# A change to a kernel

A Trainium2 kernel in raw Bass. Each change is traced through the code before it is run; then its result is given, and at the end why.

## The inputs

The reference program's inputs, by name, type and shape:

~~~text
L0_attn_x: float32 [32, 256, 128]
L0_attn_ln_w: float32 [128]
L0_attn_ln_b: float32 [128]
L0_attn_wq: float32 [16, 128, 8]
L0_attn_wk: float32 [16, 128, 8]
L0_attn_wv: float32 [16, 128, 8]
L0_attn_wo: float32 [128, 128]
L0_ffn_W: float32 [128, 128]
L0_ffn_b: float32 [128]
L0_ffn_lora_down: float32 [4, 100]
L0_ffn_lora_up: float32 [50, 4]
L0_ffn_down_aux: float32 [100, 128]
L0_ffn_up_aux: float32 [128, 50]
~~~

## The kernel

This version passes the check below. Parts that the changes do not touch are left out, as marked.

~~~python
from contextlib import ExitStack
import concourse.bass as bass
from concourse import mybir
F32 = mybir.dt.float32
BF16 = mybir.dt.bfloat16
ALU = mybir.AluOpType
ACT = mybir.ActivationFunctionType
AX = mybir.AxisListType
P = 128
BATCHES, SEQ, D = 32, 256, 128
HEADS = 16
HD = D // HEADS
NB = SEQ // P
PARTS = 3
PART_ROWS = PARTS * HD
SPLIT_ROWS = PARTS * PART_ROWS
MAX_PARTS = 2
SCORE_ROWS = SPLIT_ROWS + MAX_PARTS
GROUP = 4
GROUPS = HEADS // GROUP
HALF = HEADS // 2
HALVES = HEADS // HALF
VW = P // GROUP
SUB = VW // 2
VBLOCK = VW + SUB
PW = SEQ + P
EPS = 1e-5
SCALE = float(HD) ** -0.5
RING = 4
STEP_FROM, LOOP_FROM, LOOP_TO, STEP_TO = 2, 8, 28, 29
RANK, DDIM, UDIM = 4, 100, 50
NORMS = 3
Q_SCALE = 2.0 ** -72
RUN = 3
FIRST_XR = 2
Q_MASK = [2.0 ** 70, 2.0 ** -5, 2.0 ** -80]
K_MASK = [0.0, -(2.0 ** -94), -(2.0 ** -19)]
K_AFTER = -(2.0 ** 56)
UNITS = 12
SCORE_BANKS = 3
SCORE_BANK = [0, 1, 2] * 4 + [0, 1, 2, 1]
def last_in_bank(h):
    g = h - 1
    while SCORE_BANK[g % HEADS] != SCORE_BANK[h]:
        g -= 1
    return g
def head(slot):
    return slot // HALF * HALF + 2 * (slot % GROUP) + slot % HALF // GROUP
class Iteration:
    def __init__(self, eng, base, u, cache):
        self.eng, self.base, self.u, self.cache = eng, base, u, cache
        self.static = isinstance(base, int)
    def runs(self, offset):
        return not self.static or 0 <= self.base + self.u + offset < BATCHES
    def follows(self, offset):
        return self.runs(offset) and (not self.static or self.base + self.u + offset > 0)
    def batch(self, offset):
        return self.base + (self.u + offset)
    def ring(self, offset):
        return ((self.base if self.static else LOOP_FROM) + self.u + offset) % RING
    def done(self, offset, per=1, extra=0):
        c = self.u + offset + 1
        if self.static:
            return per * min(max(0, self.base + c), BATCHES + extra)
        if (c, per) not in self.cache:
            self.cache[c, per] = self.eng.snap((self.base + c) * per if per > 1 else self.base + c)
        return self.cache[c, per]
    def parity(self, offset):
        return ((self.base if self.static else LOOP_FROM) + self.u + offset) % 2
def iterate(eng, first, step, last):
    first(Iteration(eng, 0, 0, {}))
    for it in range(STEP_FROM, LOOP_FROM):
        step(Iteration(eng, it, 0, {}))
    with eng.Fori(LOOP_FROM, LOOP_TO - RING + 1, RING) as base:
        cache = {}
        for u in range(RING):
            step(Iteration(eng, base, u, cache))
    for it in range(LOOP_TO, STEP_TO):
        step(Iteration(eng, it, 0, {}))
    last(Iteration(eng, 0, 0, {}))
def build(nc, x, ln_w, ln_b, wq, wk, wv, wo, w_t, bias, down_t, up_t, down_aux, up_aux_t, out):
    with ExitStack() as ctx:
        def sb(name, shape, dt=F32):
            return ctx.enter_context(nc.sbuf_tensor(name, shape, dt))
        def sem(name):
            return ctx.enter_context(nc.semaphore(name))
        def sems(name, n):
            return [sem(f"{name}{i}") for i in range(n)]
        def bank(name):
            return ctx.enter_context(nc.psum_tensor(name, [P, 512], F32))
        max_bank = [bank(f"max_bank{i}") for i in range(2)]
        score_bank = [bank(f"score_bank{i}") for i in range(SCORE_BANKS)]
        pv_bank = bank("pv_bank")
        bank6 = bank("bank6")
        bank7 = bank("bank7")
# ... lines 96 to 122 left out
        v_ext = [sb(f"v_ext{i}", [P, NB, HEADS, VBLOCK]) for i in range(RING)]
# ... lines 124 to 130 left out
        pv_s = [sb(f"pv_s{i}", [P, SEQ]) for i in range(HALVES)]
# ... lines 132 to 139 left out
        q_rows = [nc.dram_tensor(f"q_rows{i}", [(PART_ROWS + MAX_PARTS) * HEADS, SEQ], BF16).ap() for i in range(2)]
        k_rows = [nc.dram_tensor(f"k_rows{i}", [(2 * PARTS - 1) * P, SEQ], BF16).ap() for i in range(2)]
# ... lines 142 to 158 left out
        s_v, s_vx = sem("v_in_bank6"), sem("v_ext_ready")
# ... lines 160 to 165 left out
        s_pv, s_pvs = sems("pv_in_bank_group", GROUPS), sems("pv_copied_half", HALVES)
# ... lines 167 to 178 left out
        N_CONST = 7
        N_MASKS = 4 + 2 * RUN
        EXPAND = 16 * 2 * PARTS
        STORES = 16 * 2
        MAX_ROWS = 16 * MAX_PARTS
        s_passed = {e: sem(f"waits_passed_{e}") for e in ("sp", "pool", "dve")}
        def alone(eng, name):
            eng.sem_inc(s_passed[name], 1)
        block = ctx.enter_context(nc.Block())
        def rows(dram, batch):
            return dram[bass.ds(batch, 1), :, :].rearrange("o (n p) d -> p (o n) d", p=P)
        Z_AT, F_AT = -6, -7
        def norms(it, o):
            return not it.static or 0 <= it.base + o < BATCHES - F_AT
        def turns(it, o):
            return it.done(o, 1, -F_AT)
        def columns(it, o):
            parts = [k for k, offset in enumerate((o, o + Z_AT, o + F_AT)) if it.runs(offset)]
            return slice(NB * parts[0], NB * parts[-1] + NB)
        def first_use(it, offset):
            return it.static and 0 <= it.base + offset < RING
        @block.sync
        def _(sp):
            def load_weights():
                for tile, dram in weights:
                    sp.dma_start(tile[:, :], dram[:, :]).then_inc(s_w, 16)
            def store_zero_rows():
                sp.wait_ge(s_zero, 1)
                for rows_of in q_rows:
                    sp.dma_start(rows_of[PARTS * P:, :], zero_rows[:, :]).then_inc(s_zero, 16)
            def load_xa(it, o):
                sp.wait_ge(s_xhat, it.done(o - RING))
                sp.wait_ge(s_xa, it.done(o - 1, 16))
                sp.dma_start(xa[it.ring(o)][:, :, :], rows(x, it.batch(o))).then_inc(s_xa, 16)
            def load_xr(it, o):
                used, landed = it.done(o - 2), it.done(o - 1, 16)
                sp.wait_ge(s_z, used)
                alone(sp, "sp")
                sp.wait_ge(s_xr, landed)
                sp.dma_start(xr[it.parity(o)][:, :, :], rows(x, it.batch(o))).then_inc(s_xr, 16)
            def store_parts(it, o):
                if it.static:
                    sp.wait_ge(s_expand[0], it.done(o - 2, EXPAND))
                    sp.wait_ge(s_expand[1], it.done(o - 2, EXPAND))
                p3 = it.done(o)
                alone(sp, "sp")
                sp.wait_ge(s_p3, p3)
                q, k = q_rows[it.parity(o)], k_rows[it.parity(o)]
                for dram, which, first, n, stored in ((q, 0, 0, PARTS, s_q_stored), (k, 1, 0, PARTS, s_stored),
                                                      (k, 1, PARTS, PARTS - 1, s_stored)):
                    sp.dma_start(dram[first * P:(first + n) * P, :].rearrange("(i p) s -> p i s", p=P),
                                 parts[:, 0:n, which, :]).then_inc(stored, 16)
            def expand(it, o):
                if it.static:
                    sp.wait_ge(s_zero, 33)
                    if first_use(it, o):
                        sp.wait_ge(s_slot[it.base + o], 2)
                sp.wait_ge(s_score[HEADS - 1], it.done(o - RING))
                alone(sp, "sp")
                sp.wait_ge(s_expand[0], it.done(o - 1, EXPAND))
# ... lines 239 to 256 left out
            def store_first_queries():
                sp.wait_ge(s_p3q, 1)
                sp.dma_start(q_rows[0][0:PARTS * P, :].rearrange("(i p) s -> p i s", p=P), parts[:, 0:PARTS, 0, :])\
                    .then_inc(s_q_stored, 16)
            def expand_first_queries(half):
                if half == 0:
                    sp.wait_ge(s_zero, 33)
                    sp.wait_ge(s_slot[0], 2)
                    sp.wait_ge(s_q_stored, 16)
                heads = slice(half * HALF, half * HALF + HALF)
                q = q_rows[0].rearrange("(r h) s -> r h s", h=HEADS)
                for turn in range(PARTS):
                    a, n = turn * PART_ROWS, PART_ROWS + (MAX_PARTS if turn == PARTS - 1 else 0)
                    sp.dma_start(qx[0][a:a + n, heads, :], q[0:n, heads, :]).then_inc(s_expand[half], 16)
            def expand_first_keys_turn():
                sp.wait_ge(s_stored, STORES)
                a = (PARTS - 1) * PART_ROWS
                k = k_rows[0].rearrange("(r h) s -> r h s", h=HEADS)
                sp.dma_start(kx[0][a:a + PART_ROWS, 0:HALF, :], k[(PARTS - 1) * HD:(PARTS - 1) * HD + PART_ROWS, 0:HALF, :])\
                    .then_inc(s_expand[0], 16)
            def load_max_rows(it, o):
                sp.wait_ge(s_mT, it.done(o))
                for part in range(MAX_PARTS):
                    sp.dma_start(qx[it.ring(o)][SPLIT_ROWS + part:SPLIT_ROWS + part + 1, :, :],
                                 mT[part * HEADS:(part + 1) * HEADS, :]).then_inc(s_mrow, 16)
            def store_y(it, o):
                made, landed = it.done(o), it.done(o - 1, 16)
                sp.wait_ge(s_st, landed)
                alone(sp, "sp")
                sp.wait_ge(s_y, made)
                sp.dma_start(rows(out, it.batch(o)), y[it.parity(o)][:, :, :]).then_inc(s_st, 16)
# ... lines 288 to 306 left out
            def step(it):
                if it.runs(-4) and not (it.static and it.base - 4 < FIRST_XR):
                    load_xr(it, -4)
                if it.runs(0):
                    expand(it, 0)
                if it.follows(4):
                    load_xa(it, 4)
                if it.runs(-7):
                    store_y(it, -7)
                if it.runs(-1):
                    load_max_rows(it, -1)
                if it.runs(1):
                    store_parts(it, 1)
# ... lines 320 to 346 left out
            iterate(sp, first, step, last)
            sp.wait_ge(s_st, 16 * BATCHES)
        @block.gpsimd
        def _(pool):
# ... lines 351 to 371 left out
            def start_masks():
                pool.memset(mask_q[:, :], 0.0).then_inc(s_mask_made, 1)
                pool.memset(mask_k[:, :], K_AFTER).then_inc(s_mask_made, 1)
                pool.wait_ge(s_mask_made, 2)
                pool.affine_select(out=mask_k[:, :], in_=mask_k[:, :], compare_op=ALU.is_ge, fill=0.0,
                                   base=RUN * SCORE_ROWS, pattern=[[1, P]], channel_multiplier=-RUN).then_inc(s_mask_made, 1)
            def fill_v(slot):
                pool.memset(v_ext[slot][:, :, :, :], 0.0).then_inc(s_vfill, 1)
                pool.wait_ge(s_vfill, 2 * slot + 1)
                pool.memset(v_ext[slot][:, :, :, SUB + HD:SUB + HD + 1], 1.0).then_inc(s_vfill, 1)
            def rstd(it, o):
                p = it.parity(o)
# ... lines 384 to 395 left out
            def normalize(to, source, p, first, signal):
                for n in range(NB):
                    ins = pool.tensor_scalar(to[:, n, :], source[:, n, :], mv[p][:, first + n, 0:1],
                                             rs[p][:, first + n:first + n + 1], ALU.subtract, ALU.mult)
                ins.then_inc(signal, 1)
            def normalize_x(it, o):
                pool.wait_ge(s_rs, turns(it, o))
                if it.static:
                    pool.wait_ge(s_xT, it.done(o - 1))
                if not it.static:
                    alone(pool, "pool")
                normalize(xhat, xa[it.ring(o)], it.parity(o), 0, s_xhat)
            def split_maxima(it, o):
                m = rowmax[it.parity(o)]
                pool.wait_ge(s_mread[UNITS - 1], it.done(o))
                if it.static:
                    pool.wait_ge(s_pad, 1)
                    pool.wait_ge(s_mTp, it.done(o - 1))
                if not it.static:
                    alone(pool, "pool")
                pool.tensor_copy(max_parts[:, :, 0, :], m[:, :, :]).then_inc(s_mp1, 1)
                pool.wait_ge(s_mp1, it.done(o))
                pool.tensor_tensor(max_parts[:, :, 1, :], m[:, :, :], max_parts[:, :, 0, :], ALU.subtract).then_inc(s_mp2, 1)
            def third_parts(it, o):
                pool.wait_ge(s_p2, it.done(o))
                pool.tensor_tensor(parts[:, 2, :, :], rest[:, :, :], parts[:, 1, :, :], ALU.subtract).then_inc(s_p3, 1)
            def mask(it, o, group):
                pool.wait_ge(s_exp[GROUP * group + GROUP - 1], it.done(o))
                if not it.static:
                    alone(pool, "pool")
                t = probs[:, GROUP * group:GROUP * group + GROUP, :].rearrange("p h (c s) -> p (h c) s", s=SEQ)[:, :, 0:P]
                pool.affine_select(out=t, in_=t, compare_op=ALU.is_ge, fill=0.0, base=0,
                                   pattern=[[0, GROUP * NB], [1, P]], channel_multiplier=-1)\
                    .then_inc(s_mask[group], 1)
            def last_rstd(nth, o, of_f):
                k, turn = (2, o - F_AT) if of_f else (1, o - Z_AT)
                p, c = turn % 2, slice(k * NB, k * NB + NB)
                pool.wait_ge(s_lmv, nth)
                pool.tensor_scalar(ve[:, c], mv[p][:, c, 1:2].rearrange("p n o -> p (n o)"), EPS, None, ALU.add)\
                    .then_inc(s_lve, 1)
                pool.wait_ge(s_lve, nth)
                pool.tensor_tensor(rs[p][:, c], ve[:, c], power[:, c], ALU.pow).then_inc(s_lrs, 1)
            def mask_last_heads(first, n):
                pool.wait_ge(s_exp[first + n - 1], BATCHES)
                t = probs[:, first:first + n, :].rearrange("p h (c s) -> p (h c) s", s=SEQ)[:, :, 0:P]
                pool.affine_select(out=t, in_=t, compare_op=ALU.is_ge, fill=0.0, base=0,
                                   pattern=[[0, n * NB], [1, P]], channel_multiplier=-1)\
                    .then_inc(s_mask[GROUPS - 1], 1)
# ... lines 444 to 474 left out
            def step(it):
                if it.runs(-1):
                    mask(it, -1, 3)
                if it.runs(0):
                    mask(it, 0, 0)
                    mask(it, 0, 1)
                if it.runs(1):
                    split_maxima(it, 1)
                if it.runs(3):
                    third_parts(it, 3)
                if norms(it, 4):
                    rstd(it, 4)
                if it.runs(4):
                    normalize_x(it, 4)
                if it.runs(0):
                    mask(it, 0, 2)
# ... lines 491 to 512 left out
                last_rstd(3, 30, True)
                last_rstd(4, 31, False)
                last_rstd(5, 31, True)
            iterate(pool, first, step, last)
        @block.scalar
        def _(act):
            def exp(it, o, h):
                act.wait_ge(s_score[h], it.done(o))
                if h % GROUP == 0 and (it.static or h in (8,)):
                    act.wait_ge(s_pv[h // GROUP], it.done(o - 1))
                act.activation(probs[:, h, 0:PW], score_bank[SCORE_BANK[h]][:, 0:PW], ACT.Exp, scale=SCALE / Q_SCALE)\
                    .then_inc(s_exp[h], 1)
            def copy_maxT(it, o):
                act.wait_ge(s_mTp, it.done(o))
                if it.static:
                    act.wait_ge(s_mrow, it.done(o - 1, MAX_ROWS))
                act.activation(mT[:, :], bank6[:, :].bitcast(BF16)[0:MAX_PARTS * HEADS, 0:SEQ], ACT.Copy)\
                    .then_inc(s_mT, 1)
            def copy_pv(it, o, half):
                act.wait_ge(s_pv[2 * half + 1], it.done(o))
                if it.static:
                    act.wait_ge(s_ot[half], it.done(o - 1))
                act.activation(pv_s[half][:, :], pv_bank[:, 0:SEQ], ACT.Copy).then_inc(s_pvs[half], 1)
            def first_parts(it, o):
                act.wait_ge(s_qk, it.done(o))
                act.wait_ge(s_q_stored, it.done(o - 1, 16))
                act.wait_ge(s_stored, it.done(o - 1, STORES))
                act.activation(parts[:, 0, :, :], bank6[:, :].rearrange("p (a s) -> p a s", a=2), ACT.Copy)\
                    .then_inc(s_p1, 1)
            def second_parts(it, o):
                act.wait_ge(s_rest, it.done(o))
                act.activation(parts[:, 1, :, :], rest[:, :, :], ACT.Copy).then_inc(s_p2, 1)
            def first_parts_half(which):
                act.wait_ge((s_q0, s_qk)[which], 1)
                act.activation(parts[:, 0, which, :], (score_bank[0], bank6)[which][:, 0:SEQ], ACT.Copy)\
                    .then_inc((s_p1q, s_p1)[which], 1)
            def second_parts_half(which):
                act.wait_ge((s_restq, s_rest)[which], 1)
                act.activation(parts[:, 1, which, :], rest[:, which, :], ACT.Copy).then_inc((s_p2q, s_p2)[which], 1)
            def store_first_keys():
                act.wait_ge(s_p3, 1)
                for first, n in ((0, PARTS), (PARTS, PARTS - 1)):
                    act.dma_start(k_rows[0][first * P:(first + n) * P, :].rearrange("(i p) s -> p i s", p=P),
                                  parts[:, 0:n, 1, :]).then_inc(s_stored, 16)
            def expand_first_keys(half):
                if half == 0:
                    act.wait_ge(s_slot[0], 2)
                    act.wait_ge(s_stored, STORES)
                heads = slice(half * HALF, half * HALF + HALF)
                k = k_rows[0].rearrange("(r h) s -> r h s", h=HEADS)
                for turn in range(PARTS - (half == 0)):
                    a = turn * PART_ROWS
                    act.dma_start(kx[0][a:a + PART_ROWS, heads, :], k[turn * HD:turn * HD + PART_ROWS, heads, :])\
                        .then_inc(s_expand[half], 16)
            def fill_queries(slot):
                act.wait_ge(s_mask_made, N_MASKS)
                act.activation(qx[slot][64:P, :, :].rearrange("p h (n s) -> p (h n) s", s=P),
                               mask_q[64:P, :].rearrange("p (o s) -> p o s", o=1).to_broadcast([64, HEADS * NB, P]),
                               ACT.Copy).then_inc(s_slot[slot], 1)
            def fill_keys(slot):
                act.wait_ge(s_mask_made, N_MASKS)
                act.activation(kx[slot][64:P, :, :].rearrange("p h (n s) -> p (h n) s", s=P),
                               mask_k[64:P, :].rearrange("p (o s) -> p o s", o=1).to_broadcast([64, HEADS * NB, P]),
                               ACT.Copy).then_inc(s_slot[slot], 1)
            def copy_v(it, o):
                act.wait_ge(s_v, it.done(o))
                if it.static:
                    act.wait_ge(s_vfill, 2 * min(RING, it.base + o + 1))
                    act.wait_ge(s_pv[GROUPS - 1], it.done(o - RING))
                act.activation(v_ext[it.ring(o)][:, :, :, SUB:SUB + HD],
                               bank7[:, 0:SEQ].rearrange("p (n h e) -> p n h e", n=NB, h=HEADS), ACT.Copy)\
                    .then_inc(s_vx, 1)
            def scale_yT(it, o):
                act.wait_ge(s_xT, it.done(o))
                if it.static:
                    act.wait_ge(s_w1, N_W1)
                    act.wait_ge(s_v, it.done(o - 1))
                act.activation(yT[:, :], bank6[:, 0:SEQ], ACT.Identity, bias=lnb_s[:, :], scale=lnw_s[:, :])\
                    .then_inc(s_yT, 1)
            def copy_attnT(it, o):
                act.wait_ge(s_aT, it.done(o))
                if it.static:
                    act.wait_ge(s_wo, it.done(o - 1))
                act.activation(attnT[:, :], bank7[:, 0:SEQ], ACT.Copy).then_inc(s_aTs, 1)
            def copy_zT(it, o):
                act.wait_ge(s_zT, it.done(o))
                if it.static:
                    act.wait_ge(s_ff, it.done(o - 1))
                act.activation(zT[:, :], bank6[:, 0:SEQ], ACT.Copy).then_inc(s_zTs, 1)
            def normalize_f(it, o, *made):
                act.wait_ge(*(made or (s_rs, turns(it, o - F_AT))))
                act.wait_ge(s_st, it.done(o - 2, 16))
                r = rs[it.parity(o - F_AT)]
                for n in range(NB):
                    ins = act.activation(y[it.parity(o)][:, n, :], f[it.parity(o)][:, n, :], ACT.Copy,
                                         scale=r[:, 2 * NB + n:2 * NB + n + 1])
                ins.then_inc(s_y, 1)
            def first(at):
# ... lines 611 to 648 left out
                exp(at, 0, 13)
                copy_pv(at, 0, 0)
                exp(at, 0, 14)
                scale_yT(at, 4)
# ... lines 653 to 662 left out
                exp(at, 1, 8)
                copy_pv(at, 0, 1)
                second_parts(at, 4)
                exp(at, 1, 9)
                exp(at, 1, 10)
                copy_v(at, 4)
                copy_maxT(at, 2)
                exp(at, 1, 11)
                exp(at, 1, 12)
                exp(at, 1, 13)
                scale_yT(at, 5)
                exp(at, 1, 14)
                copy_pv(at, 1, 0)
                exp(at, 1, 15)
                exp(at, 2, 0)
                copy_attnT(at, 0)
                exp(at, 2, 1)
                exp(at, 2, 2)
                exp(at, 2, 3)
                copy_zT(at, 0)
                exp(at, 2, 4)
                exp(at, 2, 5)
                exp(at, 2, 6)
                exp(at, 2, 7)
                first_parts(at, 5)
                exp(at, 2, 8)
                second_parts(at, 5)
                copy_v(at, 5)
                copy_pv(at, 1, 1)
                copy_maxT(at, 3)
                exp(at, 2, 9)
                exp(at, 2, 10)
            def step(it):
                if it.runs(0):
                    exp(it, 0, 11)
                    exp(it, 0, 12)
                    exp(it, 0, 13)
                    copy_pv(it, 0, 0)
                    exp(it, 0, 14)
                    exp(it, 0, 15)
                if it.runs(1):
                    exp(it, 1, 0)
                if it.runs(-1):
                    copy_attnT(it, -1)
                if it.runs(1):
                    exp(it, 1, 1)
                    exp(it, 1, 2)
                    exp(it, 1, 3)
                if it.runs(4):
                    scale_yT(it, 4)
                if it.runs(1):
                    exp(it, 1, 4)
                    exp(it, 1, 5)
                if it.runs(-1):
                    copy_zT(it, -1)
                if it.runs(1):
                    exp(it, 1, 6)
                    exp(it, 1, 7)
                if it.runs(4):
                    first_parts(it, 4)
                if it.runs(1):
                    exp(it, 1, 8)
                if it.runs(4):
                    second_parts(it, 4)
                if it.runs(0):
                    copy_pv(it, 0, 1)
                if it.runs(4):
                    copy_v(it, 4)
                if it.runs(2):
                    copy_maxT(it, 2)
                if it.runs(1):
                    exp(it, 1, 9)
                if it.runs(-3):
                    normalize_f(it, -3)
                if it.runs(1):
                    exp(it, 1, 10)
            def last(at):
                exp(at, 29, 11)
                copy_attnT(at, 28)
                exp(at, 29, 12)
                exp(at, 29, 13)
                exp(at, 29, 14)
                exp(at, 30, 0)
                exp(at, 29, 15)
                exp(at, 30, 1)
                exp(at, 30, 2)
                exp(at, 30, 3)
                copy_pv(at, 29, 0)
                exp(at, 30, 4)
                exp(at, 30, 5)
# ... lines 753 to 758 left out
                exp(at, 30, 11)
                copy_pv(at, 29, 1)
                copy_maxT(at, 31)
                exp(at, 30, 12)
# ... lines 763 to 765 left out
                exp(at, 30, 15)
                copy_pv(at, 30, 0)
                copy_attnT(at, 29)
                exp(at, 31, 0)
# ... lines 770 to 800 left out
        def _(dve):
# ... lines 802 to 808 left out
            def low_rank(stage):
                dve.wait_ge(s_low, stage + 1)
                if stage == 0:
                    dve.tensor_copy(bias_t[:, :], pv_bank[:, 0:D])
                    dve.tensor_copy(low1[:, :], pv_bank[0:RANK, D:2 * D]).then_inc(s_lowc, 1)
                elif stage == 1:
                    dve.tensor_copy(low2[:, :], pv_bank[0:UDIM, 0:D]).then_inc(s_lowc, 1)
                elif stage == 2:
                    dve.wait_ge(s_w, N_W)
                    dve.tensor_tensor(wd_s[:, :], pv_bank[:, 0:D], w_raw[:, :], ALU.add).then_inc(s_lowc, 1)
                    dve.wait_ge(s_const, N_CONST)
                    dve.wait_ge(s_lowc, 3)
                    dve.tensor_tensor(wi_s[:, :], wd_s[:, :], ident[:, :], ALU.add).then_inc(s_lowc, 1)
                elif stage == 3:
                    dve.tensor_copy(bias_s[:, :], pv_bank[:, D:2 * D])
                    dve.tensor_copy(wc_s[:, :], pv_bank[:, 0:D]).then_inc(s_lowc, 1)
                else:
                    dve.tensor_copy(wf_s[:, :], pv_bank[:, 0:D]).then_inc(s_lowc, 1)
            def scale_wq():
                dve.wait_ge(s_w1, N_W1)
                dve.tensor_scalar(wq_t[:, :], wq_s[:, :], Q_SCALE, None, ALU.mult).then_inc(s_wqt, 1)
            def fill_queries(slot):
                dve.wait_ge(s_mask_made, N_MASKS)
                dve.tensor_copy(qx[slot][64:P, :, :].rearrange("p h (n s) -> p (h n) s", s=P),
                                mask_q[64:P, :].rearrange("p (o s) -> p o s", o=1).to_broadcast([64, HEADS * NB, P]))\
                    .then_inc(s_slot[slot], 1)
            def fill_keys(slot):
                dve.wait_ge(s_mask_made, N_MASKS)
                dve.tensor_copy(kx[slot][64:P, :, :].rearrange("p h (n s) -> p (h n) s", s=P),
                                mask_k[64:P, :].rearrange("p (o s) -> p o s", o=1).to_broadcast([64, HEADS * NB, P]))\
                    .then_inc(s_slot[slot], 1)
            def normalize_x(it, o):
                dve.wait_ge(s_rs, turns(it, o))
                dve.wait_ge(s_xT, it.done(o - 1))
                p = it.parity(o)
                for n in range(NB):
                    ins = dve.tensor_scalar(xhat[:, n, :], xa[it.ring(o)][:, n, :], mv[p][:, n, 0:1], rs[p][:, n:n + 1],
                                            ALU.subtract, ALU.mult)
                ins.then_inc(s_xhat, 1)
            def copy_attnT(it, o):
                dve.wait_ge(s_aT, it.done(o))
                dve.wait_ge(s_wo, it.done(o - 1))
                dve.tensor_copy(attnT[:, :], bank7[:, 0:SEQ]).then_inc(s_aTs, 1)
            def copy_zT(it, o):
                dve.wait_ge(s_zT, it.done(o))
                dve.wait_ge(s_ff, it.done(o - 1))
                dve.tensor_copy(zT[:, :], bank6[:, 0:SEQ]).then_inc(s_zTs, 1)
            def normalize_f(it, o, *made):
                dve.wait_ge(*(made or (s_rs, turns(it, o - F_AT))))
                dve.wait_ge(s_y, it.done(o - 1))
                dve.wait_ge(s_st, it.done(o - 2, 16))
                r = rs[it.parity(o - F_AT)]
                for n in range(NB):
                    ins = dve.tensor_scalar(y[it.parity(o)][:, n, :], f[it.parity(o)][:, n, :], r[:, 2 * NB + n:2 * NB + n + 1], None,
                                            ALU.mult)
                ins.then_inc(s_y, 1)
            def norm_stats(it, o):
                if it.static:
                    dve.wait_ge(s_mv, turns(it, o - 1))
                for k, (offset, loaded, per) in enumerate(((o, s_xa, 16), (o + Z_AT, s_z, 1), (o + F_AT, s_f, 1))):
                    if it.runs(offset):
                        source = (xa[it.ring(offset)], z, f[it.parity(offset)])[k]
                        dve.wait_ge(loaded, it.done(offset, per))
                        for n in range(NB):
                            ins = dve.bn_stats(st[:, k * NB + n, :], source[:, n, :])
                ins.then_inc(s_stat, 1)
# ... lines 875 to 887 left out
            def last_norm(nth, o, of_f):
# ... lines 889 to 891 left out
                dve.wait_ge(ready, o + 1)
                dve.wait_ge(s_mv, BATCHES - F_AT - 3)
                if nth > 1:
                    dve.wait_ge(s_lmv, nth - 1)
                for n in range(NB):
                    ins = dve.bn_stats(st[:, k * NB + n, :], source[:, n, :])
                ins.then_inc(s_lstat, 1)
                dve.wait_ge(s_rs, BATCHES - F_AT - 3)
                dve.wait_ge(s_f, BATCHES - 2)
                dve.wait_ge(s_y, turn - 2 + F_AT + 1)
                dve.wait_ge(s_lstat, nth)
# ... lines 903 to 905 left out
            def row_max(it, o, unit):
                quad, kind = unit // 3, unit % 3
                dve.wait_ge(s_mscore[unit], it.done(o))
                if it.static and unit == 0:
                    dve.wait_ge(s_mp2, it.done(o - 2))
                m, b = rowmax[it.parity(o)], max_bank[unit % 2]
                if kind == 0:
                    to, of = m[:, 0, quad * GROUP:quad * GROUP + GROUP], b[:, :].rearrange("p (h s) -> p h s", s=P)
                else:
                    h = quad * GROUP + 2 * (kind - 1)
                    to, of = m[:, 1, h:h + 2], b[:, :].rearrange("p (h s) -> p h s", s=SEQ)
                dve.tensor_reduce(to, of, AX.X, ALU.max).then_inc(s_mread[unit], 1)
            def second_rest(it, o):
                dve.wait_ge(s_p1, it.done(o))
                if it.static:
                    dve.wait_ge(s_p3, it.done(o - 1))
                dve.tensor_tensor(rest[:, :, :], bank6[:, :].rearrange("p (a s) -> p a s", a=2),
                                  parts[:, 0, :, :], ALU.subtract).then_inc(s_rest, 1)
            def pvT(bank):
                return bank[:, 0:SEQ].rearrange("p (n c w) -> p n c w", n=NB, c=HALF)
            def reciprocals(it, o, half, bank=bank7):
                dve.wait_ge(s_ot[half], it.done(o))
                dve.reciprocal(rden[half][:, :, :], pvT(bank)[:, :, :, HD]).then_inc(s_rden[half], 1)
            def divide(it, o, half, bank=bank7):
                dve.wait_ge(s_rden[half], it.done(o))
                if it.static:
                    dve.wait_ge(s_aT, it.done(o - 1))
                if not it.static:
                    alone(dve, "dve")
                dve.tensor_tensor(attn[:, :, half * HALF * HD:(half + 1) * HALF * HD].rearrange("p n (c e) -> p n c e", c=HALF),
                                  pvT(bank)[:, :, :, 0:HD],
                                  rden[half][:, :, :].rearrange("p n (c o) -> p n c o", o=1).to_broadcast([P, NB, HALF, HD]),
                                  ALU.mult).then_inc(s_norm[half], 1)
            def rest_half(which):
                dve.wait_ge((s_p1q, s_p1)[which], 1)
                dve.tensor_tensor(rest[:, which, :], (score_bank[0], bank6)[which][:, 0:SEQ], parts[:, 0, which, :], ALU.subtract)\
                    .then_inc((s_restq, s_rest)[which], 1)
            def third_parts_half(which):
                dve.wait_ge((s_p2q, s_p2)[which], 1)
                dve.tensor_tensor(parts[:, 2, which, :], rest[:, which, :], parts[:, 1, which, :], ALU.subtract)\
                    .then_inc((s_p3q, s_p3)[which], 1)
            def residual(it, o):
                dve.wait_ge(s_wo, it.done(o))
                dve.wait_ge(s_xr, it.done(o, 16))
                if it.static:
                    dve.wait_ge(s_zT, it.done(o - 1))
                dve.scalar_tensor_tensor(out=z[:, :, :], in0=xr[it.parity(o)][:, :, :], scalar=2.0,
                                         in1=bank7[:, 0:SEQ].rearrange("p (n d) -> p n d", n=NB),
                                         op0=ALU.mult, op1=ALU.add).then_inc(s_z, 1)
            def scale_ff(it, o, bank=bank7, made=()):
                dve.wait_ge(s_ff, it.done(o))
                dve.wait_ge(*(made or (s_rs, turns(it, o - Z_AT))))
                if it.static:
                    dve.wait_ge(s_y, it.done(o - 2))
# ... lines 960 to 1058 left out
            def step(it):
                if norms(it, 4):
                    norm_stats(it, 4)
                    norm_aggregate(it, 4)
                if it.runs(-1):
                    reciprocals(it, -1, 1)
                if it.runs(2):
                    row_max(it, 2, 0)
                    row_max(it, 2, 1)
                if it.runs(-1):
                    divide(it, -1, 1)
                if it.runs(2):
                    row_max(it, 2, 2)
                    row_max(it, 2, 3)
                if it.runs(-2):
                    scale_ff(it, -2)
                if it.runs(2):
                    row_max(it, 2, 4)
                    row_max(it, 2, 5)
                    row_max(it, 2, 6)
                if it.runs(-1):
                    residual(it, -1)
                if it.runs(2):
                    row_max(it, 2, 7)
                    row_max(it, 2, 8)
                if it.runs(0):
                    reciprocals(it, 0, 0)
                if it.runs(2):
                    row_max(it, 2, 9)
                    row_max(it, 2, 10)
                if it.runs(0):
                    divide(it, 0, 0)
                if it.runs(2):
                    row_max(it, 2, 11)
                if it.runs(4):
                    second_rest(it, 4)
# ... lines 1095 to 1146 left out
        def _(pe):
            def low_rank(stage):
# ... lines 1149 to 1156 left out
                elif stage == 2:
                    pe.wait_ge(s_lowc, 2)
                    ins = pe.matmul(pv_bank[:, 0:D], low2[:, :], uaux_s[:, :], start=True, stop=True)
                elif stage == 3:
                    pe.wait_ge(s_lowc, 4)
                    pe.matmul(pv_bank[:, D:2 * D], bias_t[:, :], center[:, :], start=True, stop=True)
                    ins = pe.matmul(pv_bank[:, 0:D], wi_s[:, :], center[:, :], start=True, stop=True)
                else:
                    pe.wait_ge(s_lowc, 5)
                    ins = pe.matmul(pv_bank[:, 0:D], wc_s[:, :], center[:, :], start=True, stop=True)
                ins.then_inc(s_low, 1)
            def bank_free(it, *users):
                for signal, offset in users:
                    if it.runs(offset):
                        pe.wait_ge(signal, it.done(offset))
                        return
            def max_scores(it, o, unit):
                q, k = qx[it.ring(o)], kx[it.ring(o)]
                quad, kind = unit // 3, unit % 3
                if unit % (UNITS // HALVES) == 0:
                    pe.wait_ge(s_expand[unit // (UNITS // HALVES)], it.done(o, EXPAND))
                pe.wait_ge(s_mread[(unit - 2) % UNITS], it.done(o if unit >= 2 else o - 1))
                b = max_bank[unit % 2]
                if kind == 0:
                    for g in range(GROUP):
                        h = quad * GROUP + g
                        ins = pe.matmul(b[:, g * P:g * P + P], q[:, h, 0:P], k[:, h, 0:P], start=True, stop=True)
                else:
                    for g in range(2):
                        h = quad * GROUP + 2 * (kind - 1) + g
                        pe.matmul(b[:, g * SEQ:g * SEQ + P], q[:, h, P:SEQ], k[:, h, P:SEQ], start=True, stop=True)
                        ins = pe.matmul(b[:, g * SEQ + P:g * SEQ + SEQ], q[0:SCORE_ROWS, h, P:SEQ],
                                        k[0:SCORE_ROWS, h, 0:P], start=True, stop=True)
                ins.then_inc(s_mscore[unit], 1)
            def scores(it, o, h):
                q, k, i = qx[it.ring(o)], kx[it.ring(o)], head(h)
                if h == 0:
                    pe.wait_ge(s_mrow, it.done(o, MAX_ROWS))
                last = last_in_bank(h)
                if it.static or h > 0:
                    pe.wait_ge(s_exp[last % HEADS], it.done(o if last >= 0 else o - 1))
                b = score_bank[SCORE_BANK[h]]
                pe.matmul(b[:, 0:SEQ], k[0:SCORE_ROWS, i, 0:P], q[0:SCORE_ROWS, i, :], start=True, stop=True)
                pe.matmul(b[:, SEQ:PW], k[0:SCORE_ROWS, i, P:SEQ], q[0:SCORE_ROWS, i, P:SEQ],
                          start=True, stop=True).then_inc(s_score[h], 1)
            def pv(it, o, group):
                r, sub = it.ring(o), group % 2
                pe.wait_ge(s_mask[group], it.done(o))
                if it.static:
                    if it.base + o == 0:
                        pe.wait_ge(s_lowc, 6)
                    if group == 0:
                        pe.wait_ge(s_vx, it.done(o))
                    if sub == 0:
                        pe.wait_ge(s_pvs[1 - group // 2], it.done(o - 1 + group // 2))
                window = slice(0, VW) if sub else slice(SUB, SUB + VW)
                for n in range(NB):
                    for g in range(GROUP):
                        h = GROUP * group + g
                        ins = pe.matmul(pv_bank[VW * g:VW * g + VW, n * P:SEQ], v_ext[r][:, n, head(h), window],
                                        probs[:, h, 0:SEQ] if n == 0 else probs[:, h, SEQ:PW],
                                        start=(n == 0 and sub == 0), stop=(n == NB - 1 and sub == 1),
                                        skip_group_check=True)
                ins.then_inc(s_pv[group], 1)
            def transpose2(to, source, signal):
                for n in range(NB):
                    ins = pe.transpose(to[:, n * P:n * P + P], source(n), ident[:, :])
                ins.then_inc(signal, 1)
            def linear(to, source, weight, signal):
                for n in range(NB):
                    ins = pe.matmul(to[:, n * D:n * D + D], source[:, n * P:n * P + P], weight[:, :],
                                    start=True, stop=True)
                ins.then_inc(signal, 1)
            def pv_last_heads(first, n):
                pe.wait_ge(s_mask[GROUPS - 1], BATCHES + (first + n == HEADS))
                window = slice(0, VW)
                for b in range(NB):
                    for h in range(first, first + n):
                        g = h % GROUP
                        ins = pe.matmul(pv_bank[VW * g:VW * g + VW, b * P:SEQ], v_ext[(BATCHES - 1) % RING][:, b, head(h), window],
                                        probs[:, h, 0:SEQ] if b == 0 else probs[:, h, SEQ:PW],
                                        start=False, stop=b == NB - 1, skip_group_check=True)
                if first + n == HEADS:
                    ins.then_inc(s_pv[GROUPS - 1], 1)
            def pv_transpose(it, o, half, bank=bank7):
                if it.static or half in ():
                    pe.wait_ge(s_pvs[half], it.done(o))
                transpose2(bank, lambda n: pv_s[half][:, n * P:n * P + P], s_ot[half])
            def attn_transpose(it, o):
                if it.static:
                    pe.wait_ge(s_norm[0], it.done(o))
                if it.static:
                    pe.wait_ge(s_norm[1], it.done(o))
                transpose2(bank7, lambda n: attn[:, n, :], s_aT)
            def project(it, o):
                pe.wait_ge(s_aTs, it.done(o))
                linear(bank7, attnT, wo_s, s_wo)
            def z_transpose(it, o):
                if it.static:
                    pe.wait_ge(s_z, it.done(o))
                transpose2(bank6, lambda n: z[:, n, :], s_zT)
            def feed_forward(it, o, bank=bank7):
                if it.static:
                    pe.wait_ge(s_zTs, it.done(o))
                linear(bank, zT, wf_s, s_ff)
            def keep_busy(n):
                for _ in range(n):
                    pe.matmul(score_bank[1][:, :], ident_b[:, :],
                              ident_b[:, :].rearrange("p (o s) -> p o s", o=1).to_broadcast([P, GROUP, P]),
                              start=True, stop=True)
            def x_transpose(it, o):
                pe.wait_ge(s_xhat, it.done(o))
                transpose2(bank6, lambda n: xhat[:, n, :], s_xT)
            def queries_keys(it, o):
                if it.static:
                    pe.wait_ge(s_wqt, 1)
                if it.static:
                    pe.wait_ge(s_yT, it.done(o))
                pe.matmul(bank6[:, 0:SEQ], wq_t[:, :], yT[:, :], start=True, stop=True)
                pe.matmul(bank6[:, SEQ:2 * SEQ], wk_s[:, :], yT[:, :], start=True, stop=True).then_inc(s_qk, 1)
            def first_queries():
                pe.wait_ge(s_wqt, 1)
                pe.wait_ge(s_yT, 1)
                pe.matmul(score_bank[0][:, 0:SEQ], wq_t[:, :], yT[:, :], start=True, stop=True).then_inc(s_q0, 1)
            def first_keys():
                pe.wait_ge(s_yT, 1)
                pe.matmul(bank6[:, 0:SEQ], wk_s[:, :], yT[:, :], start=True, stop=True).then_inc(s_qk, 1)
            def values(it, o):
                if it.static:
                    pe.wait_ge(s_w, N_W)
                    pe.wait_ge(s_yT, it.done(o))
                linear(bank7, yT, wv_s, s_v)
            def max_transpose(it, o):
                pe.wait_ge(s_mp2, it.done(o))
                for n in range(NB):
                    ins = pe.transpose(bank6[:, :].bitcast(BF16)[:, n * P:n * P + P], mpart[:, n, :], ident_b[:, :])
                ins.then_inc(s_mTp, 1)
            def first(at):
# ... lines 1295 to 1307 left out
                queries_keys(at, 1)
                pe.wait_ge(s_vx, at.done(0))
                values(at, 1)
                keep_busy(14)
# ... lines 1312 to 1324 left out
                max_scores(at, 0, 5)
                pe.wait_ge(s_vx, at.done(1))
                values(at, 2)
                max_scores(at, 0, 6)
# ... lines 1329 to 1370 left out
                scores(at, 0, 10)
                pe.wait_ge(s_vx, at.done(2))
                values(at, 3)
                scores(at, 0, 11)
# ... lines 1375 to 1389 left out
                max_scores(at, 2, 5)
                pe.wait_ge(s_vx, at.done(3))
                pv_transpose(at, 0, 0)
                max_scores(at, 2, 6)
# ... lines 1394 to 1422 left out
                scores(at, 1, 13)
                pe.wait_ge(s_vx, at.done(4))
                pv_transpose(at, 0, 1)
                max_scores(at, 3, 2)
# ... lines 1427 to 1430 left out
                max_scores(at, 3, 4)
                pv(at, 1, 1)
                max_scores(at, 3, 5)
                scores(at, 1, 15)
# ... lines 1435 to 1442 left out
                pe.wait_ge(s_aTs, at.done(0))
                project(at, 0)
                max_scores(at, 3, 8)
                scores(at, 2, 4)
                max_scores(at, 3, 9)
                pe.wait_ge(s_yT, at.done(5))
                z_transpose(at, 0)
                pe.wait_ge(s_z, at.done(0))
                pv_transpose(at, 1, 0)
                scores(at, 2, 5)
                scores(at, 2, 6)
                max_scores(at, 3, 10)
                pe.wait_ge(s_zTs, at.done(0))
                queries_keys(at, 5)
                scores(at, 2, 7)
                max_scores(at, 3, 11)
                scores(at, 2, 8)
            def step(it):
                if it.runs(-1):
                    pv(it, -1, 2)
                    pv(it, -1, 3)
                if it.runs(3):
                    if it.static:
                        bank_free(it, (s_norm[0], -1), (s_z, -2), (s_aTs, -2), (s_f, -3), (s_norm[1], -2), (s_vx, 2))
                    else:
                        pe.wait_ge(s_norm[0], it.done(-1))
                    values(it, 3)
                if it.runs(0):
                    scores(it, 0, 9)
                    scores(it, 0, 10)
                if it.runs(1):
                    if it.static:
                        bank_free(it, (s_rest, 3), (s_zTs, -2), (s_yT, 3), (s_mT, 0))
                    else:
                        pe.wait_ge(s_rest, it.done(3))
                    max_transpose(it, 1)
                if it.runs(0):
                    scores(it, 0, 11)
                if it.runs(2):
                    max_scores(it, 2, 0)
                    max_scores(it, 2, 1)
                if it.runs(-1):
                    if it.static:
                        bank_free(it, (s_vx, 3), (s_norm[0], -1), (s_z, -2), (s_aTs, -2), (s_f, -3), (s_norm[1], -2))
                    else:
                        pe.wait_ge(s_vx, it.done(3))
                    pv_transpose(it, -1, 1)
                if it.runs(0):
                    pv(it, 0, 0)
                    pv(it, 0, 1)
                if it.runs(2):
                    max_scores(it, 2, 2)
                if it.runs(0):
                    scores(it, 0, 12)
                    scores(it, 0, 13)
                if it.runs(2):
                    max_scores(it, 2, 3)
                if it.runs(-2):
                    if it.static:
                        bank_free(it, (s_norm[1], -1), (s_vx, 3), (s_norm[0], -1), (s_z, -2), (s_aTs, -2), (s_f, -3))
                    else:
                        pe.wait_ge(s_norm[1], it.done(-1))
                    feed_forward(it, -2)
                if it.runs(0):
                    scores(it, 0, 14)
                if it.runs(2):
                    max_scores(it, 2, 4)
                if it.runs(0):
# ... lines 1511 to 1519 left out
                if it.runs(-1):
                    if it.static:
                        bank_free(it, (s_f, -2), (s_norm[1], -1), (s_vx, 3), (s_norm[0], -1), (s_z, -2), (s_aTs, -2))
                    else:
                        pe.wait_ge(s_f, it.done(-2))
# ... lines 1525 to 1572 left out
            def last(at):
# ... lines 1574 to 1661 left out
                scores(at, 31, 12)
                pe.wait_ge(s_mread[11], BATCHES)
                feed_forward(at, 29, max_bank[1])
                scores(at, 31, 13)
# ... lines 1666 to 1671 left out
                pv(at, 31, 2)
                pe.wait_ge(s_mread[10], BATCHES)
                pv_transpose(at, 31, 0, max_bank[0])
                pv_last_heads(HEADS - GROUP, GROUP - 1)
                pv_last_heads(HEADS - 1, 1)
                pe.wait_ge(s_zTs, at.done(29))
                z_transpose(at, 30)
                pe.wait_ge(s_exp[12], BATCHES)
                pv_transpose(at, 31, 1, score_bank[0])
                pe.wait_ge(s_f, at.done(29))
# ... lines 1682 to 1694 left out
def kernel(**inputs):
# ... lines 1696 to 1698 left out
    def of(name):
        return np.asarray(inputs[name])
    def heads_inner(w):
        return w.transpose(1, 2, 0).reshape(D, D)
# ... lines 1703 to 1719 left out
    args = [nc.dram_tensor(k, a.shape, mybir.dt.from_np(a.dtype), kind="ExternalInput").ap() for k, a in arrays.items()]
    out = nc.dram_tensor("out", (BATCHES, SEQ, D), F32, kind="ExternalOutput").ap()
# ... lines 1722 to 1725 left out
~~~

## The check

Each version is built for the chip and then run in the instruction-level simulator with its race detector on. The run must end, and the outputs must be finite and agree with the reference within bounds. A version can fail by a data race, a semaphore race, a deadlock, NaN or inf, wrong values, a read of memory that it has not written, or a refusal by the build. The simulator fills memory that was never written with NaN and refuses most reads of bytes that still belong to an earlier tile. The race detector takes semaphore waits and drains, with what follows from them, as order. Queue order serves between TensorE's matmuls and transposes, except in the row-tile case below; on another engine it does not order a compute instruction's write after an earlier compute instruction's read, whatever the distance. It also counts as data races, when nothing orders them, two engines on one PSUM bank and 32-partition quadrant, reads included; two matmuls from different row tiles of one tiling mode into one bank and quadrant; and two Pool instructions in which different Q7 cores both read or both write the same 16 partitions, the cores being counted from each operand's start partition. A wait on an engine's compute instruction covers its earlier compute instructions. Most reads of SBUF or PSUM bytes last written under another tensor's name are refused, padding included.

## Change 1, to the kernel above

~~~diff
--- before.py
+++ after.py
@@ -528,11 +528,11 @@
                     act.wait_ge(s_mrow, it.done(o - 1, MAX_ROWS))
                 act.activation(mT[:, :], bank6[:, :].bitcast(BF16)[0:MAX_PARTS * HEADS, 0:SEQ], ACT.Copy)\
                     .then_inc(s_mT, 1)
-            def copy_pv(it, o, half):
+            def copy_pv(it, o, half, bank=pv_bank):
                 act.wait_ge(s_pv[2 * half + 1], it.done(o))
                 if it.static:
                     act.wait_ge(s_ot[half], it.done(o - 1))
-                act.activation(pv_s[half][:, :], pv_bank[:, 0:SEQ], ACT.Copy).then_inc(s_pvs[half], 1)
+                act.activation(pv_s[half][:, :], bank[:, 0:SEQ], ACT.Copy).then_inc(s_pvs[half], 1)
             def first_parts(it, o):
                 act.wait_ge(s_qk, it.done(o))
                 act.wait_ge(s_q_stored, it.done(o - 1, 16))
@@ -687,17 +687,19 @@
                 first_parts(at, 5)
                 exp(at, 2, 8)
                 second_parts(at, 5)
-                copy_v(at, 5)
                 copy_pv(at, 1, 1)
                 copy_maxT(at, 3)
                 exp(at, 2, 9)
                 exp(at, 2, 10)
             def step(it):
                 if it.runs(0):
+                    copy_pv(it, 0, 0, bank7)
                     exp(it, 0, 11)
+                if it.runs(3):
+                    copy_v(it, 3)
+                if it.runs(0):
                     exp(it, 0, 12)
                     exp(it, 0, 13)
-                    copy_pv(it, 0, 0)
                     exp(it, 0, 14)
                     exp(it, 0, 15)
                 if it.runs(1):
@@ -726,8 +728,6 @@
                     second_parts(it, 4)
                 if it.runs(0):
                     copy_pv(it, 0, 1)
-                if it.runs(4):
-                    copy_v(it, 4)
                 if it.runs(2):
                     copy_maxT(it, 2)
                 if it.runs(1):
@@ -1199,21 +1199,23 @@
                 pe.matmul(b[:, 0:SEQ], k[0:SCORE_ROWS, i, 0:P], q[0:SCORE_ROWS, i, :], start=True, stop=True)
                 pe.matmul(b[:, SEQ:PW], k[0:SCORE_ROWS, i, P:SEQ], q[0:SCORE_ROWS, i, P:SEQ],
                           start=True, stop=True).then_inc(s_score[h], 1)
-            def pv(it, o, group):
+            def pv(it, o, group, bank=pv_bank):
                 r, sub = it.ring(o), group % 2
                 pe.wait_ge(s_mask[group], it.done(o))
                 if it.static:
                     if it.base + o == 0:
                         pe.wait_ge(s_lowc, 6)
-                    if group == 0:
-                        pe.wait_ge(s_vx, it.done(o))
-                    if sub == 0:
-                        pe.wait_ge(s_pvs[1 - group // 2], it.done(o - 1 + group // 2))
+                if group == 0:
+                    pe.wait_ge(s_vx, it.done(o))
+                if sub == 0 and bank is pv_bank:
+                    if it.static:
+                        pe.wait_ge(s_pvs[0], it.done(o - 1 + group // 2))
+                    pe.wait_ge(s_pvs[1], it.done(o - 1))
                 window = slice(0, VW) if sub else slice(SUB, SUB + VW)
                 for n in range(NB):
                     for g in range(GROUP):
                         h = GROUP * group + g
-                        ins = pe.matmul(pv_bank[VW * g:VW * g + VW, n * P:SEQ], v_ext[r][:, n, head(h), window],
+                        ins = pe.matmul(bank[VW * g:VW * g + VW, n * P:SEQ], v_ext[r][:, n, head(h), window],
                                         probs[:, h, 0:SEQ] if n == 0 else probs[:, h, SEQ:PW],
                                         start=(n == 0 and sub == 0), stop=(n == NB - 1 and sub == 1),
                                         skip_group_check=True)
@@ -1239,8 +1241,7 @@
                 if first + n == HEADS:
                     ins.then_inc(s_pv[GROUPS - 1], 1)
             def pv_transpose(it, o, half, bank=bank7):
-                if it.static or half in ():
-                    pe.wait_ge(s_pvs[half], it.done(o))
+                pe.wait_ge(s_pvs[half], it.done(o))
                 transpose2(bank, lambda n: pv_s[half][:, n * P:n * P + P], s_ot[half])
             def attn_transpose(it, o):
                 if it.static:
@@ -1458,17 +1459,19 @@
                 max_scores(at, 3, 11)
                 scores(at, 2, 8)
             def step(it):
+                if it.runs(0):
+                    scores(it, 0, 9)
                 if it.runs(-1):
                     pv(it, -1, 2)
                     pv(it, -1, 3)
-                if it.runs(3):
+                if it.runs(0):
                     if it.static:
                         bank_free(it, (s_norm[0], -1), (s_z, -2), (s_aTs, -2), (s_f, -3), (s_norm[1], -2), (s_vx, 2))
                     else:
                         pe.wait_ge(s_norm[0], it.done(-1))
-                    values(it, 3)
+                    pv(it, 0, 0, bank7)
+                    pv(it, 0, 1, bank7)
                 if it.runs(0):
-                    scores(it, 0, 9)
                     scores(it, 0, 10)
                 if it.runs(1):
                     if it.static:
@@ -1478,6 +1481,9 @@
                     max_transpose(it, 1)
                 if it.runs(0):
                     scores(it, 0, 11)
+                if it.runs(3):
+                    pe.wait_ge(s_pvs[0], it.done(0))
+                    values(it, 3)
                 if it.runs(2):
                     max_scores(it, 2, 0)
                     max_scores(it, 2, 1)
@@ -1487,9 +1493,6 @@
                     else:
                         pe.wait_ge(s_vx, it.done(3))
                     pv_transpose(it, -1, 1)
-                if it.runs(0):
-                    pv(it, 0, 0)
-                    pv(it, 0, 1)
                 if it.runs(2):
                     max_scores(it, 2, 2)
                 if it.runs(0):
~~~

### Trace

1. Hunks in order.
 - `copy_pv` gains `bank=pv_bank` and reads `bank[:, 0:SEQ]` into `pv_s[half]`.
 - ACT `first` loses `copy_v(at, 5)`.
 - ACT `step` opens with `copy_pv(it, 0, 0, bank7)` and runs `copy_v(it, 3)` after exp 11. The old half-0 copy and `copy_v(it, 4)` go.
 - `pv` gains `bank`. `s_vx` is now waited in the loop too, and the `s_pvs` waits are rewritten and apply only to `pv_bank`.
 - `pv_transpose` always waits `s_pvs[half]`.
 - PE `step`: `scores(it, 0, 9)` comes first. Groups 0 and 1 of batch it go to `bank7` where `values` was. `values(it, 3)` moves behind scores 11 and a wait on `s_pvs[0]`.

2. Is every batch's V still copied once? Visible `first` lines copy batch 4, and batch 5 was the removed one. `copy_v(it, 3)` covers 5..10 at it=2..7, 11..30 in the loop (bases 8 to 24, u 0..3), and 31 at it=28. PE's `values(it, 3)` makes the same batches in the same steps, so the count and order of `s_v` and `s_vx` hold.

3. Slot of `v_ext`: batch it+3 uses slot (it-1)%4, last read by batch it-1. Those last reads are `pv(it, -1, 2)` and `pv(it, -1, 3)`, issued earlier in the same PE step. In the loop `copy_v` has only `act.wait_ge(s_v, it.done(o))`; `values` follows group 3 on the PE, and a wait on an engine's compute instruction covers its earlier compute instructions. In static steps `s_pv[3]` at `done(-1)` is the same event. At it=2, slot 1 is overwritten after batch 1 has been read.

4. `bank7` before the new writes. The last earlier occupant is the half-0 transpose of batch it-1, read by DVE's `reciprocals` and `divide`. The code keeps `pe.wait_ge(s_norm[0], it.done(-1))` or the static equivalent, whose first entry runs from it=2 on. In `first`, the last visible `bank7` write is `pv_transpose(at, 1, 0)`, which agrees. DVE has therefore left the bank when `pv` starts.

5. `bank7` after them. ACT reads it after `s_pv[1]` reaches it+1; `values` waits `s_pvs[0]` at it+1; `copy_v` reads after `s_v`; `pv_transpose(it, -1, 1)` waits `s_vx` at `done(3)`. No two engines meet in the bank at any of those handovers. Later `bank7` uses in the step are partly left out, but their printed waits on `s_norm[1]` and `s_f` did not move.

6. Does accumulation work in `bank7`? Group 0, n=0 has start true for each g, writing partitions 32g..32g+31, columns 0:256. Each g is its own quadrant; the Trainium skill's PSUM page states that such a start clears the whole bank on just the quadrants written, so one g does not harm another. The n=1 matmul adds onto columns 128:256, and group 1 adds onto both. No other TensorE write enters `bank7` between them. All 128 partitions of 0:256 are written under the name `bank7` before ACT reads. Contraction uses all 128 rows, hence no differing row tiles.

7. `pv_bank` in the loop now holds half 1 only. `pv(it, -1, 2)` waits `s_pvs[1]` at `done(-2)`, the copy of batch it-2. At it=2, batch 1 half 0 still sits in `pv_bank` from `first`; the static wait `s_pvs[0]` at `done(o - 1 + group // 2)` = 2 protects it. In `last`, `pv(at, 29, 0)` waits both copies of batch 28. The additional static waits concern copies that precede, on ACT, ones already required.

8. `probs`: loop-body exps wait `s_pv` only for h=8. Group 0 and 1 of batch it are overwritten by `exp(it, 1, 0..7)`, after ACT's `copy_pv(it, 0, 0, bank7)` waited `s_pv[1]` at it+1. Group 3 of batch it follows the preceding step's `copy_pv(.., 1)`, which waited `s_pv[3]` of batch it-1. Both overwrites are ordered by waits.

9. `pv_s[0]` is rewritten without an `s_ot` wait in the loop. Its earlier reader is the half-0 transpose of batch it-1 in PE step it-1, before the matmul that raises `s_pv[1]` for batch it. Covered. `rden[0]` needs the same care: the new `reciprocals` follows `s_ot[0]` of batch it, which follows PE's wait on `s_norm[0]` of it-1.

10. `yT`: `scale_yT(it, 4)` overwrites what `values(it, 3)` reads, with no `s_v` wait in the loop. ACT passed `copy_v(it, 3)`, which waits `s_v` at it+4, earlier in the same step. That closes it.

11. Score banks: scores 9 uses bank 0, last read by exp 6, waited through `s_exp[6]`. Scores 10 wait exp 7 and scores 11 wait exp 8. Loop `scores` h=0 has no such wait, but the score 15 wait on exp 13 covers exp 12; the move of `copy_pv` does not change it.

12. Is there a cycle? ACT at the end of step it-1 runs `copy_pv(.., 1)`, `copy_maxT`, exp 9, `normalize_f`, exp 10, then the new copy.
 - PE step it: scores 9 needs exp 6; group 3 needs mask 3 of it-1; groups 0 and 1 need masks from exp 3 and exp 7. All precede that ACT `copy_pv`.
 - `max_transpose` needs `s_rest`, from `first_parts`, also before it; so `copy_maxT` is released without the half-0 copy.
 - PE's wait on `s_pvs[0]` comes after scores 9, 10 and 11, which release exp 9 and exp 10. ACT reaches the copy, then exp 11, then `copy_v` once `values` is out.
 - DVE's `reciprocals(it, -1, 1)` waits on `pv_transpose`, reached after `copy_v`; `max_scores` 0 and 1 before it need reads of the previous step and, for 0, `s_expand[0]` of batch it+2.
 - At it=2, ACT's tail of `first` follows the same pattern with batch 2. Had `copy_v(at, 5)` stayed there it would have blocked; it is removed.

13. Tail: step 28 runs `copy_pv(28, 0, 0, bank7)` and V of batch 31. `last` begins with batch 29 exp 11, whose copies default to `pv_bank`, matching `pv` there as far as printed. Lines 1574 to 1661 are left out; the diff does not alter them.

14. New register values: `done(3)` on ACT gives c from 4 to 7, all already made by `done(2)` to `done(4)` over the four unrolled trips. PE's new `done(0)` and `done(-2)` likewise add no new kind.

15. Weighing: no fault found. The riskiest access is `pv` into `bank7` ahead of `values`, closed by `s_norm[0]` before it and `pe.wait_ge(s_pvs[0], it.done(0))` after it. The remaining doubt lies in unseen lines of the PE step. The forecast is that it passes.

Verdict before the run: it passes the check (chance of passing: 86 in 100).

### Result

The version passed the check.

## Why change 1 passed

A near version failed with a data race:

~~~text
PsumBankConflict: PSUM bank conflict (core 0): PE WRITE(pv_bank) and the earlier Activation READ(pv_bank) both use PSUM bank 5, partitions 0-31, and nothing orders them: the earlier instruction is Activation instruction #63 and engine PE is only synchronized with Activation instructions through #62.
Prior Instruction I-1530 : ACT Activation wait:S[pvT_in_bank_half1]>=0 out=[dt.float32@pv_s1_set:[[256, 128], [1, 256]]] in=[dt.float32@pv_bank_set+256:[[512, 128], [1, 256]], 0, 1, 0] func=ActivationFunctionType.Copy  update:S[pv_copied_half1]++1
[cut]
~~~

From that version to this one (the hunks that bear on the fault; 7 others are left out):

~~~diff
--- before.py
+++ after.py
@@ -529,9 +529,9 @@
                 act.activation(mT[:, :], bank6[:, :].bitcast(BF16)[0:MAX_PARTS * HEADS, 0:SEQ], ACT.Copy)\
                     .then_inc(s_mT, 1)
-            def copy_pv(it, o, half):
+            def copy_pv(it, o, half, bank=pv_bank):
                 act.wait_ge(s_pv[2 * half + 1], it.done(o))
                 if it.static:
                     act.wait_ge(s_ot[half], it.done(o - 1))
-                act.activation(pv_s[half][:, :], pv_bank[:, half * SEQ:half * SEQ + SEQ], ACT.Copy).then_inc(s_pvs[half], 1)
+                act.activation(pv_s[half][:, :], bank[:, 0:SEQ], ACT.Copy).then_inc(s_pvs[half], 1)
             def first_parts(it, o):
                 act.wait_ge(s_qk, it.done(o))
@@ -1208,11 +1208,13 @@
                 if group == 0:
                     pe.wait_ge(s_vx, it.done(o))
-                if sub == 0:
-                    pe.wait_ge(s_pvs[half], it.done(o - 1))
+                if sub == 0 and bank is pv_bank:
+                    if it.static:
+                        pe.wait_ge(s_pvs[0], it.done(o - 1 + group // 2))
+                    pe.wait_ge(s_pvs[1], it.done(o - 1))
                 window = slice(0, VW) if sub else slice(SUB, SUB + VW)
                 for n in range(NB):
                     for g in range(GROUP):
                         h = GROUP * group + g
-                        ins = pe.matmul(pv_bank[VW * g:VW * g + VW, half * SEQ + n * P:half * SEQ + SEQ], v_ext[r][:, n, head(h), window],
+                        ins = pe.matmul(bank[VW * g:VW * g + VW, n * P:SEQ], v_ext[r][:, n, head(h), window],
                                         probs[:, h, 0:SEQ] if n == 0 else probs[:, h, SEQ:PW],
                                         start=(n == 0 and sub == 0), stop=(n == NB - 1 and sub == 1),
~~~

The easiest place to break was `pv_bank`, which both halves of a batch share outside `step`. The rule is in the check's statement and the Trainium skill's PSUM page: two engines must be ordered per bank and 32-partition quadrant, whatever the columns.

The near version put the halves in separate columns of that bank and waited only `pe.wait_ge(s_pvs[half], it.done(o - 1))`. Its message names an ACT read at `pv_bank_set+256` whose wait is `>=0`, so it is `copy_pv` of batch 0, half 1. The PE write is likely `pv` group 0 of batch 1: it needed only `s_pvs[0]` at 1, the copy of half 0. Activation #63 stayed unordered although the columns differ. Group 2 did wait for `s_pvs[1]`; group 3, with sub 1, has no such wait of its own.

Here any group with sub 0 on `pv_bank` runs `pe.wait_ge(s_pvs[1], it.done(o - 1))`, and in static code also waits `s_pvs[0]`. Before the change, in static code, `s_pvs[1 - group // 2]` gave group 0 the same order.

In steps, groups 0 and 1 go to `bank7`, taken after `s_norm[0]` of batch it-1 and given up by `pe.wait_ge(s_pvs[0], it.done(0))` before `values(it, 3)`. Thus the steps write only half 1 into `pv_bank`.

On a chip. No chip run of this version is shown, and a pass in the simulator leaves that open.

The trace in hindsight. The forecast was right. Step 7 decided `pv_bank`, and steps 4 and 5 decided `bank7`.

Recounted: loop steps 8 to 27 give V batches 11 to 30; the static wait at it=2 is `s_pvs[0]` at 2; `done(3)` gives c from 4 to 7.

Step 7 worked its waits for it=2 and batch 29, but not for batch 1 group 0, where the near version likely broke; its remark on waits "already required" covers that case.

Step 9's half-0 transpose in PE step it-1 and step 7's `pv(at, 29, 0)` rest on left-out lines. Step 13 says its own limit. The pass settles, for the simulator, the doubt about unseen PE lines and the cycle of step 12.

To carry over. When a change splits or moves matmul output between PSUM banks, check that each TensorE write waits for every other engine's last access to that bank and quadrant, including copies of different columns.
